# A change to a kernel

A Trainium2 kernel in raw Bass. Each change is traced through the code before it is run; then its result is given, and at the end why.

## The inputs

From the reference program:

~~~python
kernel_name = 'mk_sandwich_d2_jaxref_r8_311a29'
~~~

The reference program's inputs, by name, type and shape:

~~~text
L0_attn_x: float32 [1, 1024, 512]
L0_attn_Wq: float32 [512, 512]
L0_attn_Wkv: float32 [512, 256]
L0_attn_Wo: float32 [512, 512]
L0_attn_bo: float32 [512]
L0_ffn_gate_t: int32 [1792, 512]
L0_ffn_up_t: int32 [1792, 512]
L0_ffn_down_t: int32 [512, 1792]
L0_ffn_gate_s: float32 [1792]
L0_ffn_up_s: float32 [1792]
L0_ffn_down_s: float32 [512]
L1_ffn_gate_w: float32 [1376, 512]
L1_ffn_up_w: float32 [1376, 512]
L1_ffn_down_w: float32 [512, 1376]
L1_ffn_gate_a: float32 [16, 512]
L1_ffn_gate_b: float32 [1376, 16]
L1_ffn_up_a: float32 [16, 512]
L1_ffn_up_b: float32 [1376, 16]
L1_ffn_down_a: float32 [16, 1376]
L1_ffn_down_b: float32 [512, 16]
~~~

## The kernel

This version passes the check below. Parts that the changes do not touch are left out, as marked.

~~~python
from contextlib import ExitStack
import concourse.bass as bass
from concourse import mybir
P = 128
T, D = 1024, 512
NT, ND = T // P, D // P
H, G, HD = 32, 8, 16
REP = H // G
TERMS = ((0, 0), (0, 1), (1, 0), (1, 1), (0, 2), (2, 0))
QROWS = HD * len(TERMS)
MROWS = 3
RING = 3
LEAD = 6
UNITS = REP * (NT // 2) * 3
NEG = -1.0e30
LN_EPS = 1.0e-5
FF0, FF1, RANK = 1792, 1376, 16
N0, N1 = FF0 // P, -(-FF1 // P)
TAIL = FF1 - (N1 - 1) * P
FF1P = N1 * P
LAGS = D // 2 + 1
TOPK = 6
SENT = -3.0e38
# ... lines 24 to 31 stand in the diff
def row_tile(pos):
    return NT - 1 - (pos - LEAD) % NT
def unit(pos, h, c):
    before = sum(REP * len(chunks(row_tile(i))) for i in range(pos))
    return before + len(chunks(row_tile(pos))) * h + c
def chunks(qt):
    if qt < NT // 2:
        return [(0, (qt + 1) * P, True)]
    return [(0, D, False), (D, (qt + 1) * P, True)]
EARLY_UNITS = REP * len(chunks(row_tile(0)))
AHEAD_UNITS = UNITS + unit(LEAD, 0, 0)
class Chain:
    def __init__(self, engine, sem, base=0):
        self.engine, self.sem, self.n = engine, sem, base
    def later(self, instruction):
        self.n = self.n + 1
        instruction.then_inc(self.sem, 1)
    def settle(self):
        self.engine.wait_ge(self.sem, self.n)
    def __call__(self, instruction):
        self.later(instruction)
        self.settle()
def build(nc, x_in, Wq, Wkv, Wo, bo, gate_t, up_t, down_t, gate_s, up_s, down_s,
          gate_w, up_w, down_w, gate_a, gate_b, up_a, up_b, down_a, down_b, dft, power, inverse, out):
    with ExitStack() as ctx:
        def sb(name, shape, dt=F32):
            return ctx.enter_context(nc.sbuf_tensor(name, shape, dt))
        def sem(name):
            return ctx.enter_context(nc.semaphore(name))
# ... lines 61 to 64 left out
        def room(kib, shape, dt=F32):
            n = 1
            for k in shape:
                n *= k
            words = -(-n * (4 if dt in (F32, I32) else 2) // 4)
            start = int(kib * 256)
            assert start + words <= ARENA * 256
            v = arena[:, start:start + words]
            v = v if dt == F32 else v.bitcast(dt)
            names = "abcd"[:len(shape)]
            if len(shape) > 1:
                v = v.rearrange("p (" + " ".join(names) + ") -> p " + " ".join(names),
                                **{names[i]: shape[i] for i in range(len(shape))})
            return v
# ... lines 79 to 81 left out
        w0g = room(37, [ND, FF0], F16)
        w0u = room(51, [ND, FF0], F16)
# ... lines 84 to 89 left out
        osb = room(176, [T])
        recb = room(180, [T])
        ctxn = room(184, [T])
        vall = room(188, [NT, G, HD])
        junk = room(192, [REP, D], BF16)
        vcur = room(196, [NT, 32])
        strip = room(197, [D], BF16)
        wq = room(80, [ND, D])
        wkv = room(88, [ND, 2 * G * HD])
        wk = room(92, [ND, P])
        xnt = room(96, [ND, T])
        xn = room(152, [NT, D])
        prep_p = [room(at, [2, D]) for at in (28, 32, 128, 132)]
        prep_n = [room(at, [4, D], F16) for at in (192, 198, 112, 116)]
        row_late = room(172, [D])
        prep_pw = room(188.25, [FF1])
# ... lines 106 to 114 stand in the diff
        w1g = room(80, [2, ND, FF1], F16)
        w1u = room(101.5, [2, ND, FF1], F16)
        xt = room(123, [NCH, 2, ND, CH], F16)
        y = room(139, [SUB, D])
        u_sb = room(143, [2, CH])
        sg = room(145, [2, CH])
        hs = room(147, [2, CH])
        hid = room(149, [2, 2, CH], F16)
        top = room(151, [SUB, 8])
        wspec = room(152, [ND, CH])
        wback = room(152, [SUB, D])
        sqp = room(156, [2, 2, ND, CH], F16)
        wt = room(164, [2, ND, CH], F16)
        sq = room(168, [2, 2, CH])
        corr = room(172, [SUB, D + 2])
        expc = room(176.25, [SUB, D])
        nat = room(180.25, [2, SUB, 2, D], F16)
# ... lines 132 to 140 left out
        mv = sb("mv", [P, NT, 2])
        var = sb("var", [P, NT])
        rstd = sb("rstd", [P, NT])
        nw = sb("nw", [P, 3, NT])
# ... lines 145 to 151 left out
        ps = ctx.enter_context(nc.psum_tensor("ps", [P, 8, 512], F32))
        def s_bank(g, u):
            if isinstance(g, int) and EARLY_UNITS <= UNITS * g + u < AHEAD_UNITS:
                return ps[:, (UNITS * g + u) % 4, :]
            return ps[:, u % 2, :]
        st_bank = lambda n: ps[:, 2 + 2 * (n % 2):4 + 2 * (n % 2), :]
        o_bank = ps[:, 6:8, :]
# ... lines 159 to 168 left out
        piece0, res_ready, pieces_ready = sem("piece0"), sem("res_ready"), sem("pieces_ready")
        pieces_stored = [sem("pieces_stored0"), sem("pieces_stored1")]
        kt_loaded, qt_loaded, ones_ready = sem("kt_loaded"), sem("qt_loaded"), sem("ones_ready")
        s_ready, s_taken = sem("s_ready"), sem("s_taken")
        m3_ready, mt_ready, mt_stored, m_loaded = sem("m3_ready"), sem("mt_ready"), sem("mt_stored"), sem("m_loaded")
        st_ready, p_ready, masked, pv_done, vcur_ready = sem("st_ready"), sem("p_ready"), sem("masked"), sem("pv_done"), sem("vcur_ready")
        o_taken, den_stored, den_loaded = sem("o_taken"), sem("den_stored"), sem("den_loaded")
        rec_ready, rec_stored, rec_loaded = sem("rec_ready"), sem("rec_stored"), sem("rec_loaded")
        ctx_ready, ctx_stored, ctx_stored_last = sem("ctx_ready"), sem("ctx_stored"), sem("ctx_stored_last")
        out_done = sem("out_done")
        def rsqrt(link, n):
            v, r = var[:, 0:n], rstd[:, 0:n]
            link(nc.vector.tensor_scalar(r.bitcast(I32), v.bitcast(I32), -0.5, float(0x5F3759DF), ALU.mult, ALU.add))
            for _ in range(3):
                link(nc.vector.tensor_tensor(nw[:, 0, 0:n], r, r, ALU.mult))
                link(nc.vector.scalar_tensor_tensor(out=nw[:, 1, 0:n], in0=nw[:, 0, 0:n], scalar=-0.5, in1=v,
# ... lines 185 to 202 stand in the diff
        y_ready, y_free = sem("y_ready"), sem("y_free")
        tr_done = [sem(f"tr_done{j}") for j in range(4 * NCH)]
        nat_ready = sem("nat_ready")
        rows_loaded, late_row_loaded = sem("rows_loaded"), sem("late_row_loaded")
        scales0_loaded, scales0_ready = sem("scales0_loaded"), sem("scales0_ready")
        w0_cast = [sem(f"w0_cast{i}") for i in range(3)]
        w0_loaded = [sem(f"w0_loaded{i}") for i in range(3)]
        lora_added = sem("lora_added")
        lora_clear, lora_split, lora_stacked = sem("lora_clear"), sem("lora_split"), sem("lora_stacked")
        lora_w_loaded = [sem(f"lora_w_loaded{i}") for i in range(4)]
        lora_in, lora_ready, lora_taken = sem("lora_in"), sem("lora_ready"), sem("lora_taken")
        lora_stored = [sem(f"lora_stored{i}") for i in range(4)]
        prep_loaded = [sem(f"prep_loaded{b}") for b in range(4)]
        prep_done = sem("prep_done")
        prep_stored = [sem(f"prep_stored{b}") for b in range(4)]
        exps_ready, pw_stored, pw_loaded = sem("exps_ready"), sem("pw_stored"), sem("pw_loaded")
        prep_chain = sem("prep_chain")
# ... lines 220 to 226 stand in the diff
        f_ready, f_taken, sq_ready, sqh_ready, sqp_ready, c_ready = (
            sem("f_ready"), sem("f_taken"), sem("sq_ready"), sem("sqh_ready"), sem("sqp_ready"), sem("c_ready"))
        top_ready, e_ready = sem("top_ready"), sem("e_ready")
        corr_taken, b_ready, unfolded = sem("corr_taken"), sem("b_ready"), sem("unfolded")
        wf_ready, wf_taken, prod_ready, prodh_ready, prodp_ready = (
            sem("wf_ready"), sem("wf_taken"), sem("prod_ready"), sem("prodh_ready"), sem("prodp_ready"))
        f1_ready = sem("f1_ready")
        x_done, pick_done = sem("x_done"), sem("pick_done")
        w16_d = [dram("w0g_d", [FF0, D], F16), dram("w0u_d", [FF0, D], F16), dram("w0d_d", [D, FF0], BF16)]
        lora_d = dram("lora_d", [2, FF1, D])
        lorad_d = dram("lorad_d", [D, FF1])
        w1n_d = dram("w1n_d", [4, FF1, D], F16)
        w1dn_d = dram("w1dn_d", [2, D, FF1P], F16)
        pw_d = dram("pw_d", [FF1P])
        drow_d = dram("drow_d", [D])
        row_b = sb("row_b", [P, D], F32)
# ... lines 243 to 252 left out
        wsum = sb("wsum", [P, 8])
        rsum = sb("rsum", [P, 8])
        notdc = sb("notdc", [P, 1])
        NB = 2 * N1 + ND
        A_AT = (0, D, 2 * D)
        NA = 2 * D + FF1
        lora_a = room(112, [NA])
        lora_ares = room(122, [NA])
        lora_ap = room(37, [3, NA], BF16)
        lora_at = room(51.5, [NA], BF16)
        lora_bs = room(56.5, [NB, P], BF16)
        lora_bt = room(63, [NB, P], BF16)
        lora_b = room(69.5, [NB, RANK])
        lora_bres = room(71.25, [NB, RANK])
        lora_out = room(176, [4, D])
        lora_w = room(152, [4, D])
# ... lines 269 to 280 stand in the diff
            return 1, (n - FIRST1) // N1, (n - FIRST1) % N1
        def rows_of(n):
            layer, _, ht = place(n)
            return TAIL if layer and ht == N1 - 1 else P
        def is_last(n):
            layer, _, ht = place(n)
            return ht == (N0, N1)[layer] - 1
        def order_of(n):
            layer, c, _ = place(n)
            return NCH * layer + c
        def y_bank(k, i):
            return (6, 4)[k % 2] + i
        def height(m, n):
            return TAIL if m < 2 and n == N1 - 1 else P
        def sp_early(sp):
            sp.dma_start(sc0[:, 0, :], gate_s.rearrange("(n p) -> p n", p=P), allow_slow_non_contiguous=True).then_inc(scales0_loaded, 16)
            sp.dma_start(sc0[:, 1, :], up_s.rearrange("(n p) -> p n", p=P), allow_slow_non_contiguous=True).then_inc(scales0_loaded, 16)
            sp.dma_start(row_b[:, :], bo.rearrange("(a d) -> a d", a=1).broadcast_to([P, D])).then_inc(rows_loaded, 16)
# ... lines 299 to 305 stand in the diff
                sp.dma_start(lora_b[:, m * N1:(m + 1) * N1 - 1, :], b[0:full, :].rearrange("(n p) r -> p n r", p=P)).then_inc(lora_in, 16)
                sp.dma_start(lora_b[0:TAIL, (m + 1) * N1 - 1, :], b[full:FF1, :]).then_inc(lora_in, 16)
            sp.dma_start(lora_b[:, 2 * N1:NB, :], down_b.rearrange("(n p) r -> p n r", p=P)).then_inc(lora_in, 16)
            for at, a in zip(A_AT, (gate_a, up_a, down_a)):
                sp.dma_start(lora_a[0:RANK, at:at + a.shape[1]], a).then_inc(lora_in, 16)
        def sp_lora_stack(sp):
            sp.wait_ge(lora_split, 1)
            sp.dma_start_transpose(lora_bt[:, :, :], lora_bs.rearrange("p n c -> p (n c)")).then_inc(lora_stacked, 16)
            for t, (_, piece) in enumerate(TERMS):
                sp.dma_start(lora_at[RANK * t:RANK * (t + 1), :], lora_ap[0:RANK, piece, :]).then_inc(lora_stacked, 16)
        def lora_tile(w, m, n, j):
            if m < 2:
                return w[m][n * P:n * P + height(m, n), :]
            return w[2][n * P:(n + 1) * P, j * (FF1 // 4):(j + 1) * (FF1 // 4)]
        def sp_weights0(sp, i):
            sp.wait_ge(w0_cast[i], 16)
# ... lines 322 to 329 left out
        def hidden_store(sp, ht, then_load=None):
# ... lines 331 to 354 left out
            sp.dma_start_transpose(dst, w1n_d[i]).then_inc(w1_loaded[loaded], 16)
        def w1d_transposes(sp, n0, n1, loaded):
            for piece in range(2):
                sp.dma_start_transpose(w1d[:, piece, n0:n1, :], w1dn_d[piece, :, n0 * P:n1 * P]).then_inc(w1_loaded[loaded], 16)
        def sp_rest(sp):
            transposes(sp, "attn", 0)
            sp.wait_ge(o_ready, SUB * NCH)
            sp.dma_start(row_late, bo.rearrange("(a d) -> a d", a=1).broadcast_to([P, D])).then_inc(late_row_loaded, 16)
            transposes(sp, "attn", 1)
            transposes(sp, "attn", 2)
            sp.wait_ge(o_free, SUB * 3)
            sp.dma_start(row_b[:, :], down_s.rearrange("(a d) -> a d", a=1).broadcast_to([P, D])).then_inc(rows_loaded, 16)
            hidden_store(sp, 8, 10)
            hidden_store(sp, 9)
            hidden_store(sp, 10)
            sp.wait_ge(exps_ready, 1)
            sp.dma_start(pw_d.rearrange("(n p) -> p n", p=P), pw1[:, :], allow_slow_non_contiguous=True).then_inc(pw_stored, 16)
# ... lines 372 to 377 stand in the diff
            transposes(sp, "ffn", 0)
            w1_transpose(sp, w1g[:, 1], 1, 0)
            transposes(sp, "attn", 3)
            down_store(sp, 0)
            w1_transpose(sp, w1u[:, 0], 2, 1)
            down_store(sp, 1)
            transposes(sp, "lags", 0)
            transposes(sp, "ffn", 1)
            down_store(sp, 2)
            down_store(sp, 3)
            sp.wait_ge(f1_ready, 1)
            sp.dma_start(drow_d.rearrange("(n p) -> p n", p=P), f1[:, :], allow_slow_non_contiguous=True).then_inc(drow_stored, 16)
            sp.wait_ge(pd_stored, 16 * ND)
            w1_transpose(sp, w1u[:, 1], 3, 1)
            transposes(sp, "rolled", 0)
            sp.wait_ge(gu_ready, FIRST1)
# ... lines 394 to 401 left out
            sp.dma_start(row_b[:, :], drow_d.rearrange("(a d) -> a d", a=1).broadcast_to([P, D])).then_inc(drow_loaded, 16)
            transposes(sp, "ffn", 3)
            transposes(sp, "rolled", 2)
            transposes(sp, "lags", 3)
            out_store(sp, 0)
            transposes(sp, "rolled", 3)
            for c in range(1, NCH):
                out_store(sp, c)
            sp.wait_ge(out_done, 16 * NCH)
        W1D_CUT = 5
        def out_store(sp, c):
            sp.wait_ge(x_done, c + 1)
            sp.dma_start(out[0].rearrange("(t p) d -> p t d", p=P)[:, SUB * c:SUB * (c + 1), :],
                         x[:, SUB * c:SUB * (c + 1), :]).then_inc(out_done, 16)
        def moments(link):
            link.settle()
# ... lines 418 to 425 stand in the diff
                                                   ALU.subtract, ALU.mult))
            link.settle()
        def shifted(link, c, to, first=False):
            was = shift[:, SUB * c:SUB * (c + 1)]
            link(nc.vector.scalar_tensor_tensor(out=was if first else moved[:, :], in0=mv[:, 0:SUB, 0], scalar=-1.0, in1=rstd[:, 0:SUB],
                                                op0=ALU.mult, op1=ALU.mult))
            if not first:
                link(nc.vector.tensor_tensor(to, was, moved[:, :], ALU.add))
        def row_stats(link, of):
            for i in range(SUB):
                link.later(nc.vector.bn_stats(stats[:, i, :], of[:, i, :]))
        def added(link, c, first=False):
            for i in range(SUB):
                xi = x[:, SUB * c + i, :]
                link.later(nc.vector.scalar_tensor_tensor(out=xi, in0=y[:, i, :], scalar=rstd[:, i:i + 1], in1=xi,
                                                          op0=ALU.mult, op1=ALU.add))
# ... lines 442 to 444 left out
            link(nc.vector.tensor_scalar(rstd[:, 0:SUB], rstd[:, 0:SUB], XS, None, ALU.mult))
        def normalised_rows(link, c):
            normalised(link, x[:, SUB * c:SUB * (c + 1), :])
        def after_attention(dve, link, c):
            for i in range(SUB):
# ... lines 450 to 452 left out
                nc.vector.tensor_tensor(y[:, i, :], ps[:, OUT_BANK[c] + i, :], bias, ALU.add).then_inc(o_free, 1)
                dve.wait_ge(o_free, n + 1)
                link.later(nc.vector.bn_stats(stats[:, i, :], y[:, i, :]))
# ... lines 456 to 459 left out
        def scaled_rows(dve, link, k):
            for i in range(SUB):
                n = SUB * k + i
                dve.wait_ge(y_ready, n + 1)
                nc.vector.tensor_tensor(y[:, i, :], ps[:, y_bank(k, i), :], row_b[:, :], ALU.mult).then_inc(y_free, 1)
                dve.wait_ge(y_free, n + 1)
                link.later(nc.vector.bn_stats(stats[:, i, :], y[:, i, :]))
# ... lines 467 to 480 left out
            row_stats(link, y)
            moments(link)
            added(link, c)
            normalised_rows(link, c)
            pieces(dve, link, use_of("rolled", c))
        def last_norm(dve, link, c):
            dve.wait_ge(drow_loaded, 16)
            scaled_rows(dve, link, NCH + c)
            moments(link)
            shifted(link, c, moved[:, :])
            for i in range(SUB):
                link.later(nc.vector.tensor_scalar(y[:, i, :], y[:, i, :], rstd[:, i:i + 1], moved[:, i:i + 1], ALU.mult, ALU.add))
            link.settle()
            xc = x[:, SUB * c:SUB * (c + 1), :]
            nc.vector.tensor_tensor(xc, xc, y, ALU.add).then_inc(x_done, 1)
# ... lines 496 to 515 stand in the diff
            dve.wait_ge(unfolded, c + 1)
        def pieces(dve, link, use):
            if use > 1:
                dve.wait_ge(tr_done[use - 2], 16 * SUB)
            for i in range(SUB):
                link.later(nc.vector.tensor_copy(nat[:, use % 2, i, 0, :], y[:, i, :]))
            link.settle()
            for i in range(SUB):
                nc.vector.tensor_tensor(nat[:, use % 2, i, 1, :], y[:, i, :], nat[:, use % 2, i, 0, :], ALU.subtract).then_inc(nat_ready, 1)
            dve.wait_ge(nat_ready, SUB * (use + 1))
        def exponent(link, to, of, least):
            link(nc.vector.tensor_scalar(to.bitcast(I32), of.bitcast(I32), EXPONENT, None, ALU.bitwise_and))
            link(nc.vector.tensor_scalar(to, to, least, None, ALU.max))
        def inverse_of(link, to, of, shift):
            link(nc.vector.tensor_scalar(to.bitcast(I32), of.bitcast(I32), -1.0, float((254 + shift) << 23), ALU.mult, ALU.add))
        def lora_pieces(dve, link):
# ... lines 532 to 536 left out
            link.later(nc.vector.tensor_copy(p[:, :, slots[0][0], :], b))
            link(nc.vector.tensor_copy(ap[0], a))
            link.later(nc.vector.tensor_tensor(r, b, p[:, :, slots[0][0], :], ALU.subtract))
            link(nc.vector.tensor_tensor(ar, a, ap[0], ALU.subtract))
            link.later(nc.vector.tensor_copy(p[:, :, slots[1][0], :], r))
            link(nc.vector.tensor_copy(ap[1], ar))
            link.later(nc.vector.tensor_tensor(p[:, :, slots[2][0], :], r, p[:, :, slots[1][0], :], ALU.subtract))
            for piece in range(2):
                for t in slots[piece][1:]:
                    link.later(nc.vector.tensor_copy(p[:, :, t, :], p[:, :, slots[piece][0], :]))
            link.settle()
            nc.vector.tensor_tensor(ap[2], ar, ap[1], ALU.subtract).then_inc(lora_split, 1)
# ... lines 549 to 563 left out
        def hidden_tiles(dve, tiles):
            for ht in tiles:
# ... lines 566 to 576 left out
                for m in range(2):
                    chain.later(nc.vector.tensor_scalar(q[0:h, 2 * m, :], p[:, m, :], ie1[0:h, m, :], None, ALU.mult))
                chain.settle()
                for m in range(2):
                    nc.vector.scalar_tensor_tensor(out=q[0:h, 2 * m + 1, :], in0=p[:, m, :], scalar=ie1[0:h, m, :],
                                                   in1=q[0:h, 2 * m, :], op0=ALU.mult, op1=ALU.subtract).then_inc(prep_done, 1)
# ... lines 583 to 590 left out
        def prepare_down(dve, link, o):
            v, e, ie, high, low = prep_dp, f1[:, o:o + 1], ie1[:, 0, :], prep_dn[:, 0, 0:FF1], prep_dn[:, 1, 0:FF1]
# ... lines 593 to 602 left out
            link(nc.vector.tensor_scalar(high, v, ie, None, ALU.mult))
            nc.vector.scalar_tensor_tensor(out=low, in0=v, scalar=ie, in1=high, op0=ALU.mult, op1=ALU.subtract).then_inc(pd_done, 1)
# ... lines 605 to 607 left out
        def peaks(dve, link, c):
            if c == 0:
                link(nc.vector.memset(corr[:, :, D:D + 2], SENT))
            for i in range(SUB):
                k = SUB * c + i
                dve.wait_ge(c_ready, k + 1)
                cr, p = corr[:, i, :], ps[:, 2 + i, :]
                link.later(nc.vector.tensor_scalar(cr[:, 0:LAGS], p[:, 0:LAGS], 2.0 ** -14, None, ALU.mult))
                nc.vector.tensor_scalar(cr[:, LAGS:D], p[:, D - LAGS:0:-1], 2.0 ** -14, None, ALU.mult).then_inc(corr_taken, 1)
                link.settle()
# ... lines 618 to 635 left out
        def spectra(dve, link, c):
            dve.wait_ge(wf_taken, 2 * (c + 1))
            dve.wait_ge(sqp_ready, 2 * (c + 1))
            half = ND // 2
            t = y.rearrange("p i (a n) -> p (i a) n", a=2)
            for j in range(half):
                a, b = spec[c % 2][:, j, :], spec[c % 2][:, half + j, :]
                al, be = wspec[:, j, :], wspec[:, half + j, :]
                link.later(nc.vector.tensor_tensor(t[:, 0, :], a, al, ALU.mult))
                link.later(nc.vector.tensor_tensor(t[:, 1, :], b, be, ALU.mult))
                link.later(nc.vector.tensor_tensor(t[:, 2, :], a, be, ALU.mult))
                link.later(nc.vector.tensor_tensor(t[:, 3, :], b, al, ALU.mult))
                link.settle()
                if j == 0:
                    link.later(nc.vector.scalar_tensor_tensor(out=a, in0=t[:, 1, :], scalar=notdc[:, 0:1], in1=t[:, 0, :],
                                                              op0=ALU.mult, op1=ALU.add))
                    link(nc.vector.tensor_tensor(b, t[:, 2, :], t[:, 3, :], ALU.subtract))
                    nc.vector.tensor_copy(b[0:1, :], t[0:1, 1, :]).then_inc(prod_ready, 1)
                else:
                    link.later(nc.vector.tensor_tensor(a, t[:, 0, :], t[:, 1, :], ALU.add))
                    nc.vector.tensor_tensor(b, t[:, 2, :], t[:, 3, :], ALU.subtract).then_inc(prod_ready, 1)
                    link.settle()
                dve.wait_ge(prod_ready, half * c + j + 1)
# ... lines 659 to 708 left out
        def lora_take(act, k):
            m, n, _ = lora_jobs[k]
# ... lines 711 to 714 left out
            nc.scalar.copy(lora_out[0:h, k % 4, 0:w], ps[0:h, lora_bank(k), 0:w]).then_inc(lora_taken, 1)
# ... lines 716 to 727 left out
        def act_rest(act):
            act.wait_ge(scales0_ready, 1)
            for n in range(TILES):
                for c in range(NCH):
                    if n == ROWS_AT[c]:
                        spectrum_take(act, c)
                    if n == LAGS_AT[c]:
                        lag_terms(act, c)
                    if n == SPEC_AT[c]:
                        weight_spectrum_take(act, c)
                    if n == PROD_AT[c]:
                        product_high(act, c)
                    if n == BACK_AT[c]:
# ... lines 741 to 745 left out
        def act_tile(act, n):
            layer, _, ht = place(n)
# ... lines 748 to 752 left out
            nc.scalar.activation(sg[0:h, b, :], ps[0:h, b, 0:CH], ACT.Silu, scale=gate[0:h, ht:ht + 1]).then_inc(sg_ready, 1)
            nc.scalar.activation(u_sb[0:h, b, :], ps[0:h, b, CH:2 * CH], ACT.Copy, scale=up[0:h, ht:ht + 1]).then_inc(gu_free, 1)
# ... lines 755 to 760 left out
        def halves(bank):
            return ps[:, bank, :].rearrange("p (f n) -> p f n", f=2)
        def spectrum_take(act, c):
            if c >= 2:
                act.wait_ge(prodp_ready, 2 * (c - 1))
            for j in range(2):
# ... lines 767 to 773 left out
                nc.scalar.copy(sqp[:, c % 2, 0, 2 * j:2 * j + 2, :], sq[:, j]).then_inc(sqh_ready, 1)
# ... lines 775 to 791 left out
        def product_high(act, c):
            act.wait_ge(c_ready, SUB * (c + 1))
            for j in range(2):
                act.wait_ge(prod_ready, 2 * c + j + 1)
                nc.scalar.copy(sqp[:, c % 2, 0, j:ND:2, :], spec[c % 2][:, j:ND:2, :]).then_inc(prodh_ready, 1)
        def back_take(act, c):
            act.wait_ge(sums_ready, c + 1)
            for i in range(SUB):
                k = SUB * c + i
                act.wait_ge(b_ready, k + 1)
                nc.scalar.activation(wback[:, i, :], ps[:, 2 + i, :], ACT.Copy, scale=rsum[:, k:k + 1]).then_inc(back_taken, 1)
        def pool_lora(pool):
            for k, (m, n, j) in enumerate(lora_jobs):
# ... lines 805 to 807 left out
                nc.gpsimd.tensor_tensor(lora_out[0:h, k % 4, 0:w], lora_out[0:h, k % 4, 0:w], lora_w[0:h, k % 4, 0:w],
                                        ALU.add).then_inc(lora_added, 1)
        def pool_rest(pool):
            for n in range(TILES):
                for c in range(NCH):
                    if n == ROWS_AT[c]:
                        power_low(pool, c)
                    if n == PROD_AT[c]:
# ... lines 816 to 820 left out
        def power_low(pool, c):
            for j in range(2):
                pool.wait_ge(sqh_ready, 2 * c + j + 1)
                nc.gpsimd.tensor_tensor(sqp[:, c % 2, 1, 2 * j:2 * j + 2, :], sq[:, j], sqp[:, c % 2, 0, 2 * j:2 * j + 2, :],
                                        ALU.subtract).then_inc(sqp_ready, 1)
        def product_low(pool, c):
            for j in range(2):
                pool.wait_ge(prodh_ready, 2 * c + j + 1)
                nc.gpsimd.tensor_tensor(sqp[:, c % 2, 1, j:ND:2, :], spec[c % 2][:, j:ND:2, :], sqp[:, c % 2, 0, j:ND:2, :],
                                        ALU.subtract).then_inc(prodp_ready, 1)
# ... lines 831 to 838 left out
        def pool_low(pool, n):
            h, b = rows_of(n), n % 2
            pool.wait_ge(hi_ready, n + 1)
            nc.gpsimd.tensor_tensor(hid[0:h, 1, b, :], hs[0:h, b, :], hid[0:h, 0, b, :], ALU.subtract).then_inc(hid_ready, 1)
        TWO = ((0, 0), (0, 1))
        THREE = ((0, 0), (0, 1), (1, 0))
        def lora_job(pe, k, m, n, j):
# ... lines 846 to 851 left out
            nc.tensor.matmul(ps[0:h, lora_bank(k), 0:w], lora_bt[0:QROWS, m * N1 + n, 0:h],
                             lora_at[0:QROWS, A_AT[m] + j * w:A_AT[m] + (j + 1) * w], start=True, stop=True).then_inc(lora_ready, 1)
        OUT_BANK = (4, 6, 4, 2)
        def pe_rest(pe):
# ... lines 856 to 858 left out
            def out_rows(c, i, chunks_of_ctx):
                for kt in chunks_of_ctx:
                    last = nc.tensor.matmul(ps[:, OUT_BANK[c] + i, :], ctxt[:, kt, (SUB * c + i) * P:(SUB * c + i + 1) * P], wo[:, kt, :],
# ... lines 862 to 880 left out
            for n in range(TILES):
                for c in range(NCH):
                    if n == ROWS_AT[c]:
                        rows_spectrum(pe, c)
                    if n == CORR_AT[c]:
                        correlate(pe, c)
                    if n == SPEC_AT[c]:
                        weight_spectra(pe, c)
                    if n == BACK_AT[c]:
# ... lines 890 to 895 left out
        STAGES = sorted([(at[c], s, c) for s, at in enumerate((ROWS_AT, CORR_AT, SPEC_AT, BACK_AT)) for c in range(NCH)])
        def banks_free(pe, stage, c):
            at = [(s, k) for _, s, k in STAGES].index((stage, c))
            if at == 0:
                pe.wait_ge(o_free, SUB * 4)
            else:
                _, before, k = STAGES[at - 1]
                pe.wait_ge((sq_ready, corr_taken, wf_taken, back_taken)[before], 2 * (k + 1))
        def folded(ft):
            return [(n, kt) for n, (f, kt) in enumerate(FORWARD) if f == ft]
        def forward(pe, x_of, ready):
            for ft in range(ND):
                product(pe, ps[:, 2 + ft // 2, CH * (ft % 2):CH * (ft % 2 + 1)], lambda w, k: dft_sb[:, w, k[0], :],
                        lambda r, k: x_of[:, r, k[1], :], ready if ft % 2 else None, folded(ft))
        def rows_spectrum(pe, c):
            pe.wait_ge(tables_loaded, 48)
            pe.wait_ge(tr_done[use_of("ffn", c)], 16 * SUB)
            banks_free(pe, 0, c)
            forward(pe, xt[:, c], f_ready)
        def correlate(pe, c):
            pe.wait_ge(sqp_ready, 2 * (c + 1))
            banks_free(pe, 1, c)
            for i in range(SUB):
                product(pe, ps[:, 2 + i, 0:LAGS], lambda w, kt: sqp[:, c % 2, w, kt, i * P:(i + 1) * P],
                        lambda r, kt: pow_sb[:, r, kt, :], c_ready)
        def weight_spectra(pe, c):
            pe.wait_ge(tr_done[use_of("lags", c)], 16 * SUB)
# ... lines 923 to 934 stand in the diff
                    last = nc.tensor.matmul(to, lhs(w, kt), rhs(r, kt), start=(kt, w, r) == (parts[0], 0, 0),
                                            stop=(kt, w, r) == (parts[-1], 1, 0))
            if ready:
                last.then_inc(ready, 1)
        def pe_hidden(pe, n):
            layer, c, ht = place(n)
            h, b = rows_of(n), n % 2
            if ht == 0:
                pe.wait_ge(tr_done[use_of(("attn", "rolled")[layer], c)], 16 * SUB)
            if n == FIRST1:
                pe.wait_ge(w1_loaded[0], 32)
                pe.wait_ge(w1_loaded[1], 32)
            if n >= 2:
                pe.wait_ge(gu_free, n - 1)
                pe.wait_ge(sg_ready, n - 1)
            terms = (TWO, THREE)[layer]
            for o in range(2):
                w = ((lambda p: w0g, lambda p: w0u), (lambda p: w1g[:, p], lambda p: w1u[:, p]))[layer][o]
                for kt in range(ND):
                    for t in terms:
                        last = nc.tensor.matmul(ps[0:h, b, CH * o:CH * (o + 1)], w(t[0])[:, kt, ht * P:ht * P + h], xt[:, c, t[1], kt, :],
                                                start=(kt, t) == (0, terms[0]), stop=(kt, t) == (ND - 1, terms[-1]))
            last.then_inc(gu_ready, 1)
        def pe_down(pe, n):
# ... lines 959 to 971 left out
            for i in range(SUB):
                for t in terms:
                    down = (w0d, w1d[:, t[1]])[layer]
                    last = nc.tensor.matmul(ps[:, y_bank(k, i), :], hid[0:h, t[0], b, i * P:(i + 1) * P], down[0:h, ht, :],
# ... lines 976 to 989 left out
        def load_q(sp, g):
            for s, (qp, _) in enumerate(TERMS):
# ... lines 992 to 1020 left out
        def ctx_store(sp, g, upper, stored=None):
# ... lines 1022 to 1025 left out
        def sp_group(sp, g, shape, upper=0, w0=None):
# ... lines 1027 to 1071 left out
        def row_max(dve, g, pos, first):
            qt = row_tile(pos)
            for h in range(REP):
                for c, (k0, k1, diagonal) in enumerate(chunks(qt)):
# ... lines 1076 to 1078 left out
                    if diagonal:
                        to = mx[:, h, qt:qt + 1] if c == 0 else mx2[:, h, qt - NT // 2:qt - NT // 2 + 1]
# ... lines 1081 to 1085 left out
                        nc.vector.tensor_tensor_reduce(
                            out=junk[:, h, 0:w], in0=s_bank(g, u)[:, 0:w], in1=strip[:, D - w:D], scale=1.0, scalar=3.0 * NEG,
                            op0=ALU.add, op1=ALU.max, accum_out=to).then_inc(s_taken, 1)
# ... lines 1089 to 1091 left out
        def max_pieces(dve, g):
            dve.wait_ge(s_taken, UNITS * (g + 1))
            n = Chain(dve, max_chain, 4 * g)
            half = NT // 2
            n(nc.vector.tensor_tensor(mx[:, :, half:NT], mx[:, :, half:NT], mx2[:, :, :], ALU.max))
# ... lines 1097 to 1100 left out
            n(nc.vector.scalar_tensor_tensor(out=mr[:, :, :], in0=mx[:, :, :], scalar=-1.0, in1=p3[:, 0],
                                             op0=ALU.mult, op1=ALU.subtract))
            n(nc.vector.tensor_copy(p3[:, 1], mr[:, :, :]))
            nc.vector.tensor_tensor(p3[:, 2], mr[:, :, :], p3[:, 1], ALU.subtract).then_inc(m3_ready, 1)
# ... lines 1105 to 1116 left out
        def dve_group(dve, g, shape):
            for kt in range(NT):
                to = ahead(g, kt, shape)
                if to:
                    row_max(dve, *to, False)
                    if to[1] == NT - 1:
                        max_pieces(dve, to[0])
# ... lines 1124 to 1142 left out
        def scores(pe, g, pos, h, c, first):
            qt = row_tile(pos)
            u = unit(pos, h, c)
            k0, k1, _ = chunks(qt)[c]
# ... lines 1147 to 1185 left out
        def pe_group(pe, g, shape):
            pe.wait_ge(m_loaded, 16 * (g + 1))
            for kt in range(NT):
                to = ahead(g, kt, shape)
                halves = 2 if kt < NT // 2 else 1
                for slot in range(REP * halves):
                    h, half = divmod(slot, halves)
                    if to:
                        scores(pe, *to, h, half, False)
                    scores_t(pe, g, kt, h, half if halves == 2 else 1, shape)
# ... lines 1196 to 1203 left out
        def _(sp):
            for half in range(2):
                sp.dma_start(x[:, 4 * half:4 * half + 4, :], x_in[0].rearrange("(t p) d -> p t d", p=P)[:, 4 * half:4 * half + 4, :]).then_inc(x_loaded[half], 16)
            sp.dma_start(wkv, Wkv.rearrange("(c p) n -> p c n", p=P)).then_inc(wkv_loaded, 16)
            sp.dma_start(wq, Wq.rearrange("(c p) n -> p c n", p=P)).then_inc(wq_loaded, 16)
            for upper in range(2):
                half = slice(upper * D // 2, (upper + 1) * D // 2)
                sp.dma_start(wo[upper * P // 2:(upper + 1) * P // 2, :, :],
                             Wo[half, :].rearrange("(c p) n -> p c n", p=P // 2)).then_inc(wo_loaded, 16)
# ... lines 1213 to 1215 left out
            for j in range(1 + ND):
# ... lines 1217 to 1220 left out
                if j == 0:
                    sp.wait_ge(pieces_stored[0], 48)
                    for s, (_, kp) in enumerate(TERMS):
# ... lines 1224 to 1255 left out
        def _(pool):
# ... lines 1257 to 1279 left out
        def _(dve):
            link = Chain(dve, dve_chain)
            link.later(nc.vector.memset(m3[:, :], 0.0))
# ... lines 1283 to 1286 left out
            for t in range(NT):
                if t == 4:
                    dve.wait_ge(x_loaded[1], 16)
                link.later(nc.vector.bn_stats(stats[:, t, :], x[:, t, :]))
            link.settle()
            for t in range(NT):
                link.later(nc.vector.bn_aggr(mv[:, t, :], stats[:, t, :]))
            link.settle()
            link(nc.vector.tensor_scalar(var[:, :], mv[:, :, 1], LN_EPS, None, ALU.add))
            rsqrt(link, NT)
            for t in range(NT):
                nc.vector.tensor_scalar(xn[:, t, :], x[:, t, :], mv[:, t, 0:1], rstd[:, t:t + 1],
                                        ALU.subtract, ALU.mult).then_inc(xn_ready, 1)
            lora_pieces(dve, link)
            for j in range(1 + ND):
# ... lines 1302 to 1306 left out
                nc.vector.tensor_tensor(res[:, b, :], ps[:, 2 + 2 * b:4 + 2 * b, :].rearrange("p b n -> p (b n)"), pc[0][:, b, :],
                                        ALU.subtract).then_inc(res_ready, 1)
                dve.wait_ge(res_ready, j + 1)
                link(nc.vector.tensor_copy(pc[1][:, b, :], res[:, b, :]))
                nc.vector.tensor_tensor(pc[2][:, b, :], res[:, b, :], pc[1][:, b, :], ALU.subtract).then_inc(pieces_ready, 1)
# ... lines 1312 to 1330 left out
        def _(act):
# ... lines 1332 to 1334 left out
            for t in range(NT):
                act.wait_ge(xnt_psum, t + 1)
                nc.scalar.copy(xnt[:, :, t * P:(t + 1) * P],
                               ps[:, t, :].rearrange("p (c q) -> p c q", c=ND)).then_inc(xnt_ready, 1)
            for j in range(1 + ND):
# ... lines 1340 to 1346 left out
                nc.scalar.copy(pc[0][:, b, :], ps[:, 2 + 2 * b:4 + 2 * b, :].rearrange("p b n -> p (b n)")).then_inc(piece0, 1)
                if j == 0:
                    act.wait_ge(v_psum, 1)
                    nc.scalar.copy(vall[:, :, :, :].rearrange("p t g d -> p (t g d)"),
                                   ps[:, 6:8, :].rearrange("p b n -> p (b n)")).then_inc(v_ready, 1)
# ... lines 1352 to 1362 left out
        def _(pe):
            pe.wait_ge(ident_ready, 1)
            for t in range(NT):
                pe.wait_ge(xn_ready, t + 1)
                for c in range(ND):
                    last = nc.tensor.transpose(ps[:, t, c * P:(c + 1) * P], xn[:, t, c * P:(c + 1) * P], ident[:, :])
# ... lines 1369 to 1372 left out
            def project(j, weights, between):
                for half in range(2):
                    for c in range(ND):
                        last = nc.tensor.matmul(ps[:, 2 + 2 * (j % 2) + half, :], weights(c), xnt[:, c, half * 512:(half + 1) * 512],
                                                start=c == 0, stop=c == ND - 1)
                        if (half, c) == (1, ND - 1):
                            last.then_inc(proj_psum, 1)
                        between(half * ND + c)
# ... lines 1381 to 1387 left out
            for t in range(NT):
                for c in range(ND):
                    last = nc.tensor.matmul(ps[:, 6 + t // 4, (t % 4) * P:(t % 4 + 1) * P], xnt[:, c, t * P:(t + 1) * P],
# ... lines 1391 to 1411 left out
                while done * left < len(LORA_LATE) * (i + 1):
                    k = LORA_LATE[done]
                    lora_job(pe, k, *lora_jobs[k])
                    done += 1
            pe.wait_ge(lora_taken, len(lora_jobs))
            pe.wait_ge(s_taken, AHEAD_UNITS)
            pe.wait_ge(ones_ready, 1)
            for_groups(pe, pe_group)
            weighted(pe, G - 1, NT - 1, 0, 1)
            pe_rest(pe)
def tables():
    import numpy as np
    n, half = np.arange(D), D // 2
    def angle(a, b):
        return 2 * np.pi * (np.outer(a, b) % D) / D
    def in_pieces(a):
# ... lines 1428 to 1443 stand in the diff
_INS = ["L0_attn_x", "L0_attn_Wq", "L0_attn_Wkv", "L0_attn_Wo", "L0_attn_bo",
        "L0_ffn_gate_t", "L0_ffn_up_t", "L0_ffn_down_t", "L0_ffn_gate_s", "L0_ffn_up_s", "L0_ffn_down_s",
        "L1_ffn_gate_w", "L1_ffn_up_w", "L1_ffn_down_w", "L1_ffn_gate_a", "L1_ffn_gate_b",
        "L1_ffn_up_a", "L1_ffn_up_b", "L1_ffn_down_a", "L1_ffn_down_b"]
_OUTS = [((1, T, D), "float32")]
def kernel(**inputs):
    import numpy as _np
    import concourse.bacc as _bacc
    from concourse import mybir as _mybir
    from concourse.bass_utils import run_bass_kernel_spmd as _run
    nc = _bacc.Bacc("TRN2", target_bir_lowering=False, num_devices=1)
    arrays, args = {}, []
    def give(name, a):
        arrays[name] = a
        args.append(nc.dram_tensor(name, a.shape, _mybir.dt.from_np(a.dtype), kind="ExternalInput").ap())
    for name in _INS:
        give(f"in_{name}_dram", _np.ascontiguousarray(inputs[name]))
    for name, a in zip(("dft", "power", "inverse"), tables()):
# ... lines 1462 to 1467 left out
~~~

## The check

Each version is built for the chip and then run in the instruction-level simulator with its race detector on. The run must end, and the outputs must be finite and agree with the reference within bounds. A version can fail by a data race, a semaphore race, a deadlock, NaN or inf, wrong values, a read of memory that it has not written, or a refusal by the build. The simulator fills memory that was never written with NaN and refuses most reads of bytes that still belong to an earlier tile.

## Change 1, to the kernel above

~~~diff
--- before.py
+++ after.py
@@ -24,8 +24,8 @@
 PICKED = 3.0e38
 NCH, SUB = 4, 2
 CH = T // NCH
-FORWARD = ((0, 0), (0, 1), (1, 2), (2, 0), (2, 1), (3, 3))
-BACK = (((0, 0), (2, D // 2), 0, D // 2), ((1, D), D // 2, P), ((3, D + P), D // 2 + P, P))
+FORWARD = ((0, 0), (0, 1), (1, 2), (1, 3), (2, 0), (2, 1), (3, 2), (3, 3))
+BACK = (((0, 0), (2, D // 2), 0), ((1, D), (3, D + D // 2), D // 2))
 F32, F16, BF16, I32 = mybir.dt.float32, mybir.dt.float16, mybir.dt.bfloat16, mybir.dt.int32
 ALU = mybir.AluOpType
 ACT = mybir.ActivationFunctionType
@@ -106,9 +106,9 @@
         prep_dp = room(193.625, [FF1])
         prep_dn = room(117.5, [2, FF1P], F16)
         dft_sb = room(16, [2, len(FORWARD), P], F16)
-        inv_sb = room(19, [2, D + D // 2], F16)
-        pow_sb = room(22, [2, ND, LAGS], F16)
-        odd = room(26.25, [SUB, D // 2])
+        pow_sb = room(20, [2, ND, LAGS], F16)
+        inv_sb = [room(24.25, [2 * D], F16), room(199, [2 * D], F16)]
+        high = room(26.25, [SUB, D // 2])
         picked = room(26.25, [D + 2])
         spec = [room(28.5, [ND, CH]), room(32.5, [ND, CH])]
         w1d = room(37, [2, N1, D], F16)
@@ -185,18 +185,6 @@
                                                     op0=ALU.mult, op1=ALU.mult))
                 link(nc.vector.scalar_tensor_tensor(out=r, in0=nw[:, 1, 0:n], scalar=1.5, in1=r,
                                                     op0=ALU.add, op1=ALU.mult))
-        def rsqrt_by_column(link, n):
-            v, r = var[:, 0:n], rstd[:, 0:n]
-            link(nc.vector.tensor_scalar(r.bitcast(I32), v.bitcast(I32), -0.5, float(0x5F3759DF - 0x40000000 - 0x400000), ALU.mult, ALU.add))
-            for _ in range(3):
-                for i in range(n):
-                    link.later(nc.vector.tensor_scalar(nw[:, 0, i:i + 1], r[:, i:i + 1], v[:, i:i + 1], r[:, i:i + 1],
-                                                       ALU.mult, ALU.mult))
-                link.settle()
-                for i in range(n):
-                    link.later(nc.vector.tensor_scalar(r[:, i:i + 1], nw[:, 0, i:i + 1], 1.5, r[:, i:i + 1],
-                                                       ALU.add, ALU.mult))
-                link.settle()
         XS, WS, TS = 2.0 ** 10, 2.0 ** 8, 2.0 ** 10
         EXPONENT = 0x7F800000
         o_ready, o_free = sem("o_ready"), sem("o_free")
@@ -220,7 +208,7 @@
         pd_loaded, pd_done, pd_stored = sem("pd_loaded"), sem("pd_done"), sem("pd_stored")
         drow_stored, drow_loaded = sem("drow_stored"), sem("drow_loaded")
         w1_loaded = [sem(f"w1_loaded{i}") for i in range(4)]
-        tables_loaded = sem("tables_loaded")
+        tables_loaded, inverse_loaded = sem("tables_loaded"), sem("inverse_loaded")
         sums_ready, back_taken = sem("sums_ready"), sem("back_taken")
         gu_ready, gu_free, sg_ready, hs_ready, hi_ready, hid_ready, down_done = (
             sem("gu_ready"), sem("gu_free"), sem("sg_ready"), sem("hs_ready"), sem("hi_ready"), sem("hid_ready"), sem("down_done"))
@@ -269,12 +257,12 @@
         lora_jobs = [(m, n, 0) for m in range(2) for n in range(N1)] + [(2, n, j) for n in range(ND) for j in range(4)]
         TILES = NCH * (N0 + N1)
         FIRST1 = NCH * N0
-        ROWS_AT = (26, 45, 64, 76)
-        CORR_AT = (28, 49, 65, 77)
-        LAGS_AT = (30, 53, 66, 78)
-        SPEC_AT = (39, 59, 71, 82)
-        PROD_AT = (43, 61, 73, 84)
-        BACK_AT = (47, 62, 74, 86)
+        ROWS_AT = (26, 46, 66, 77)
+        CORR_AT = (28, 49, 68, 78)
+        LAGS_AT = (33, 56, 69, 81)
+        SPEC_AT = (40, 61, 73, 85)
+        PROD_AT = (45, 63, 75, 87)
+        BACK_AT = (48, 65, 76, 88)
         def place(n):
             if n < FIRST1:
                 return 0, n // N0, n % N0
@@ -299,7 +287,6 @@
         def sp_tables(sp):
             sp.dma_start(dft_sb, dft.rearrange("i (c p) n -> p i c n", p=P)).then_inc(tables_loaded, 16)
             sp.dma_start(pow_sb, power.rearrange("i (c p) n -> p i c n", p=P)).then_inc(tables_loaded, 16)
-            sp.dma_start(inv_sb, inverse.rearrange("i p n -> p i n")).then_inc(tables_loaded, 16)
         def sp_lora(sp):
             full = (N1 - 1) * P
             for m, b in enumerate((gate_b, up_b)):
@@ -372,6 +359,7 @@
             for b in range(4):
                 sp.wait_ge(prep_stored[b], 16 * len(range(b, N1, 4)))
             down_load(sp, 0)
+            sp.dma_start(inv_sb[1], inverse[1]).then_inc(inverse_loaded, 16)
             sp.wait_ge(pw_stored, 16)
             sp.dma_start(prep_pw[:, :], pw_d[0:FF1].rearrange("(a n) -> a n", a=1).broadcast_to([P, FF1])).then_inc(pw_loaded, 16)
             w1_transpose(sp, w1g[:, 0], 0, 0)
@@ -418,8 +406,8 @@
             for i in range(SUB):
                 link.later(nc.vector.bn_aggr(mv[:, i, :], stats[:, i, :]))
             link.settle()
-            link(nc.vector.tensor_scalar(var[:, 0:SUB], mv[:, 0:SUB, 1], LN_EPS, -0.5, ALU.add, ALU.mult))
-            rsqrt_by_column(link, SUB)
+            link(nc.vector.tensor_scalar(var[:, 0:SUB], mv[:, 0:SUB, 1], LN_EPS, None, ALU.add))
+            rsqrt(link, SUB)
         def normalised(link, of):
             for i in range(SUB):
                 link.later(nc.vector.tensor_scalar(y[:, i, :], of[:, i, :], mv[:, i, 0:1], rstd[:, i:i + 1],
@@ -496,20 +484,13 @@
             dve.wait_ge(x_done, c + 1)
         H2 = D // 2
         def fold(link):
-            low, high = y[:, :, 0:H2], y[:, :, H2:D]
-            link.later(nc.vector.tensor_tensor(odd, low, high, ALU.subtract))
+            low, top_half = y[:, :, 0:H2], y[:, :, H2:D]
+            link(nc.vector.tensor_copy(high, top_half))
+            link(nc.vector.tensor_tensor(top_half, low, high, ALU.subtract))
             link(nc.vector.tensor_tensor(low, low, high, ALU.add))
-            rising, falling = odd[:, :, 1:P], odd[:, :, H2 - 1:P:-1]
-            link.later(nc.vector.tensor_tensor(y[:, :, H2 + 1:H2 + P], rising, falling, ALU.subtract))
-            link.later(nc.vector.tensor_tensor(y[:, :, H2 + P:D - 1], rising, falling, ALU.add))
-            link(nc.vector.tensor_copy(y[:, :, H2:D:H2 - 1], odd[:, :, 0:H2:P]))
         def unfold(dve, link, c):
-            z = wback
             dve.wait_ge(back_taken, SUB * (c + 1))
-            even, cosine, sine = z[:, :, 0:H2], z[:, :, H2 + 1:H2 + P], z[:, :, H2 + P:D - 1]
-            link.later(nc.vector.tensor_tensor(odd[:, :, 1:P], cosine, sine, ALU.add))
-            link.later(nc.vector.tensor_tensor(odd[:, :, H2 - 1:P:-1], sine, cosine, ALU.subtract))
-            link(nc.vector.tensor_copy(odd[:, :, 0:H2:P], z[:, :, H2:D:H2 - 1]))
+            even, odd = wback[:, :, 0:H2], wback[:, :, H2:D]
             link.later(nc.vector.tensor_tensor(y[:, :, 0:H2], even, odd, ALU.add))
             nc.vector.tensor_tensor(y[:, :, H2:D], even, odd, ALU.subtract).then_inc(unfolded, 1)
             link.settle()
@@ -923,12 +904,13 @@
             banks_free(pe, 2, c)
             forward(pe, wt, wf_ready)
         def back(pe, c):
+            pe.wait_ge(inverse_loaded, 16)
             pe.wait_ge(prodp_ready, 2 * (c + 1))
             banks_free(pe, 3, c)
             for i in range(SUB):
-                for *parts, to, width in BACK:
-                    product(pe, ps[:, 2 + i, to:to + width], lambda w, k: sqp[:, c % 2, w, k[0], i * P:(i + 1) * P],
-                            lambda r, k: inv_sb[:, r, k[1]:k[1] + width], b_ready if to + width == D else None, parts)
+                for *parts, to in BACK:
+                    product(pe, ps[:, 2 + i, to:to + D // 2], lambda w, k: sqp[:, c % 2, w, k[0], i * P:(i + 1) * P],
+                            lambda r, k: inv_sb[r][:, k[1]:k[1] + D // 2], b_ready if to else None, parts)
         def product(pe, to, lhs, rhs, ready, parts=range(ND)):
             for kt in parts:
                 for w, r in THREE:
@@ -1428,16 +1410,16 @@
         high = a.astype(np.float16)
         return np.stack([high, (a - high).astype(np.float16)])
     even, odd = 2 * np.arange(P), 2 * np.arange(P) + 1
-    low, rising, falling = n[:half], n[:P], n[1:P + 1]
+    low = n[:half]
     cosines, sines = np.cos(angle(low, even)), np.sin(angle(low, even))
     sines[:, 0] = np.cos(angle(low, [half]))[:, 0]
-    forward = np.concatenate([cosines, np.cos(angle(rising, odd)), sines, np.sin(angle(falling, odd))], 0)
+    forward = np.concatenate([cosines, np.cos(angle(low, odd)), sines, np.sin(angle(low, odd))], 0)
     twice = np.where(even == 0, 1.0, 2.0)[:, None] / D
     nyquist = np.cos(angle([half], n))[0] / D
     power = [twice * np.cos(angle(even, n)), 2.0 / D * np.cos(angle(odd, n))]
     power = np.concatenate(power + [2.0 / D * np.cos(angle(even, n)), power[1]], 0)
     back = np.concatenate([twice * np.cos(angle(even, low)), -2.0 / D * np.sin(angle(even, low)),
-                           2.0 / D * np.cos(angle(odd, rising)), -2.0 / D * np.sin(angle(odd, falling))], 1)
+                           2.0 / D * np.cos(angle(odd, low)), -2.0 / D * np.sin(angle(odd, low))], 1)
     power[half] = nyquist
     back[0, half:D] = nyquist[:half]
     return in_pieces(forward * 2.0 ** 10), in_pieces(power[:, :LAGS] * 2.0 ** 18), in_pieces(back * 2.0 ** 18)
~~~

### Trace

1. Hunks in order.
 - FORWARD grows from 6 to 8 pairs, and BACK becomes two equal halves of width D // 2.
 - Arena: `dft_sb` is larger, `pow_sb` moves to 20, `inv_sb` becomes a list at 24.25 and 199, and `high` replaces `odd` at 26.25.
 - `rsqrt_by_column` is removed.
 - Semaphore `inverse_loaded` is added.
 - The ROWS_AT ... BACK_AT tile numbers move.
 - `sp_tables` loses the inverse load.
 - `sp_rest` gains a load of `inv_sb[1]`.
 - `moments` uses `rsqrt`.
 - `fold` and `unfold` are simplified.
 - `back` waits on `inverse_loaded` and indexes `inv_sb[r]`.
 - The host tables get full-width odd blocks.

2. Arena bytes. `dft_sb` holds 2·8·128 halves = 4096 B, so 16 to 20 KiB. `pow_sb` holds 2·4·257·2 = 4112 B, so 20 to 24.016, below 24.25. `inv_sb[0]` holds 1024 halves = 2 KiB, so 24.25 to 26.25. `high` holds 2·256·4 = 2 KiB, ending at 28.25, below `spec` at 28.5. `inv_sb[1]` covers 199 to 201. Nothing overlaps among the low ones.

3. Does `inv_sb[1]` collide with others near 199? `prep_dp` starts at 193.625 and takes 1376·4 = 5504 B = 5.375 KiB, ending exactly at 199. `prep_n[1]` at 198 takes 4 KiB, ending at 202, so it does cover those bytes. The new DMA follows `sp.wait_ge(prep_stored[b], 16 * len(range(b, N1, 4)))` for all four b, on the same queue. With N1 = 11 the counts are 3, 3, 3, 2 stores. All hidden stores have landed by then, so the bytes are free. `strip` ends at 198. Closed.

4. Table shapes. Forward rows are 4·256 = 1024 = 8·128, matching `dft_sb`'s second dimension under `(c p) n`. Back columns are 4·256 = 1024 = 2·D, matching `inv_sb[1]` from `inverse[1]`, a [128, 1024] F16 array. FORWARD folding: ft 0 takes kt 0, 1; ft 1 takes kt 2, 3; ft 2 takes 0, 1; ft 3 takes 2, 3. After `fold`, y's low half is the sum and its top half the difference, so even frequencies use blocks 0 and 1 and odd ones use blocks 2 and 3. This agrees.

5. `fold` order: `link(tensor_copy(high, top_half))` settles, then top_half = low − high settles, then low = low + high settles. Each dependent Vector operation has a wait, which the Trainium skill's VectorE page names as a cure for a stale same-engine read after write. `unfold` reads `wback` after `back_taken` reaches SUB·(c+1), and forms even + odd and even − odd. The BACK halves fill columns 0:256 (even) and 256:512 (odd). Values agree.

6. `moments`: var = variance + LN_EPS, settled, then `rsqrt(link, 2)` over var and rstd [P, 2]. The initial norm calls the same routine with NT, with every step linked. The removed column routine had carried the factor −0.5 in v, and the new first line has dropped it. Consistent.

7. Who fills `inv_sb[0]`? The hunk shows `sp_tables` whole. It now holds `dma_start(dft_sb, ...)` with +16 on `tables_loaded`, `dma_start(pow_sb, ...)` with +16, and then `def sp_lora`. The only new load is `sp.dma_start(inv_sb[1], inverse[1])`, which increments `inverse_loaded`. No printed line writes 24.25 to 26.25 as the inverse table. The first r = 0 term of `back` would read `inv_sb[0][:, 0:256]` without a load.

8. The count on `tables_loaded`. Before the change it was three DMAs of 16 = 48. `rows_spectrum` opens with `pe.wait_ge(tables_loaded, 48)`, and that line is not in any hunk. Now the total is 2·16 = 32. Could another incrementer supply 16? `inverse_loaded` is a separate semaphore, and no other printed instruction increments `tables_loaded`. The call of `sp_tables` is in left-out, unchanged text. Three DMAs met 48 exactly there, so one call is what the constant matches.

9. Following PE: in `pe_rest`, tiles n = 0 to 25 run. At n = 26 = ROWS_AT[0], `rows_spectrum(pe, 0)` is called. PE waits for 48 while the semaphore stays at 32. PE never issues the forward products, so `f_ready` stays at 0 and ACT's `spectrum_take` has nothing to take. Further gate/up tiles are not produced either. SP's `sp.wait_ge(gu_ready, FIRST1)` needs 4·14 = 56 tiles and never passes, and `out_done` cannot reach 64. All engines stall.

10. Remaining places. BACK_AT[0] = 48 comes after the stall, so the read of the unloaded `inv_sb[0]` is never reached. CORR_AT 28, LAGS_AT 33, SPEC_AT 40 and the rest are also after 26. In order over all stages, 26, 28, 40, 46, 48, 48, 49, 61 and so on, STAGES sorts the tie at 48 as... a check of the numbers: ROWS_AT is 26, 46, 66, 77; CORR_AT 28, 49, 68, 78; BACK_AT 48, 65, 76, 88. So 48 occurs once, and step 10's second 48 was an error. No ties exist among the four bank stages. The new DMA on SP is an ordinary copy with no legality concern.

11. Weighing. Layout, mathematics and Vector ordering all hold. Two faults share one cause, the missing load of `inv_sb[0]`: the wait for 48 against a total of 32, and an unloaded operand in `back`. The wait comes first, at tile 26 against tile 48, and holds on every schedule. The forecast is a hang of the tensor queue in `rows_spectrum(pe, 0)`.

Verdict before the run: it deadlocks (chance of passing: 3 in 100).

### Result

The version deadlocked.

~~~text
DeadlockException: Deadlock detected!
simulate(): machine quiescent with 15 timeline(s) still parked — deadlock:
  The program has branches, so an instruction said to be still to come may never run.
  Core 0: PE is stuck at I-8323 (EventSemaphore, just before kernel.py:917): tables_loaded (Sem218) is 32 and must be >= 48. Everything found on this core that adds to it has run; SP
~~~

## Trying a fix

Steps 7 to 9 found this: `tables_loaded` is 32 and must be >= 48, which is PE's wait in `rows_spectrum`. A repair must supply the missing 16 or lower the count, and fill `inv_sb[0]`. Loading it in `sp_tables` does both, whereas lowering the count alone would leave `back` an unloaded operand.

~~~diff
--- before.py
+++ after.py
@@ -288,4 +288,5 @@
             sp.dma_start(dft_sb, dft.rearrange("i (c p) n -> p i c n", p=P)).then_inc(tables_loaded, 16)
             sp.dma_start(pow_sb, power.rearrange("i (c p) n -> p i c n", p=P)).then_inc(tables_loaded, 16)
+            sp.dma_start(inv_sb[0], inverse[0]).then_inc(tables_loaded, 16)
         def sp_lora(sp):
             full = (N1 - 1) * P
~~~

Three loads again make 48, and PE's wait in `rows_spectrum` covers `inv_sb[0]` before `back` reads it. Source and destination are both [128, 1024] halves. The old tables ended near 26.02 KiB and this load ends at 26.25, so a little new space is written early; its previous owner stands in left-out lines and is likely finished. The moved tile numbers could also expose a hidden stall past tile 26. Both risks look small. Chance of passing: 88 in 100.

The patched version passed the check.

The pass confirms that the count reaches 48 and that `back` finds `inv_sb[0]` written; the patched version was not run on a chip. The patch cures the fault and gives up nothing of the change: the table stays split and `inv_sb[1]` keeps its own later load. That the bytes up to 26.25 KiB had an earlier owner, and that it had finished, was a guess at left-out lines; the check reported no conflict there.

## Why change 1 failed

The rule is in the code: a wait for at least a count passes only if increments that can run before it sum to at least that count, and, with the tables loaded by SP as here, each part of a table that is read needs a load that a wait before its reader covers. Before the change, one load filled the whole of `inv_sb` and counted on `tables_loaded`, so the wait in `rows_spectrum` protected the later reads in `back` as well.

A chip would hang too: the semaphore could not reach its count, and the Trainium skill's page on debugging hangs names an unsatisfiable semaphore wait as a usual cause of a hang (not run on a chip).

The trace in hindsight. The forecast was right, with the right cause. Step 8 decided it by the count. The call of `sp_tables` stands in left-out text, and the step inferred one call from the old total; the message bears that out. Step 9 placed the stall at tile 26, which agrees with the code; the message does not give the tile.

Step 10's "46, 48, 48, 49" is false: 48 occurs once, in `BACK_AT`, and the step corrected itself. Step 2's "Nothing overlaps among the low ones" holds only for the buffers it lists: `picked` also starts at 26.25 and shares bytes with `high`, as it did with `odd` before the change.

The second fault, the unloaded `inv_sb[0]` of step 7, was in the code but masked by the deadlock, so no run showed it alone. The patched version does not have it. Its pass also supports the layout, table, Vector-ordering and `rsqrt` arguments of steps 2 to 6 as far as the simulator checks them.

To carry over. When one load is split into parts with separate semaphores, match every part of the buffer to a load that writes it, then sum the increments left on the old semaphore and compare them with each unchanged wait.
